# Reordering attention-tail work against the first attention quad in the self- and cross-attention steps (tensor and vector engine schedules)

A Trainium2 kernel in raw Bass, reviewed for correctness before it was run.

## The reference

~~~python
import numpy as np
import jax
import jax.numpy as jnp
def _softmax(x, axis=-1):
    return jax.nn.softmax(x, axis=axis)
def _gelu(x):
    return jax.nn.gelu(x, approximate=True)
def _silu(x):
    return jax.nn.silu(x)
def _sigmoid(x):
    return jax.nn.sigmoid(x)
def _layernorm(x, axis=-1, eps=1e-05):
    m = jnp.mean(x, axis=axis, keepdims=True)
    v = jnp.var(x, axis=axis, keepdims=True)
    return (x - m) / jnp.sqrt(v + eps)
def _scatter_add(tgt, idx, src, axis=0):
    return tgt.at[idx].add(src)
def _segment_sum(src, seg, n):
    return jax.ops.segment_sum(src, seg, n)
kernel_name = 'mk_xattn_seq_d2_seqx_r4_7d4b79'
def setup_inputs(seed: int=0):
    np.random.seed(seed)
    _w = jnp.asarray
    def _rec_inputs():
        import jax
        import jax.numpy as jnp
        _rk = jax.random.key(seed)
        x = 0.0003765 + 1 * jax.random.normal(jax.random.fold_in(_rk, 1), (8, 256, 256), jnp.float32)
        _lenS = 256 - jax.random.randint(jax.random.fold_in(_rk, 7), (8,), 0, max(1, 256 // 4) + 1, jnp.int32)
        _lenS2 = 256 - jax.random.randint(jax.random.fold_in(_rk, 8), (8,), 0, max(1, 256 // 4) + 1, jnp.int32)
        _ctx_1024P = jax.random.normal(jax.random.fold_in(_rk, 11), (8, 16, 256), jnp.float32)
        _ctx_1024c = jax.random.dirichlet(jax.random.fold_in(_rk, 511), 0.3 * jnp.ones((16,), jnp.float32), (8, 256))
        _ctx_1024t = jnp.einsum('bsk,bkd->bsd', _ctx_1024c, _ctx_1024P)
        _ctx_1024t = _ctx_1024t * jax.lax.rsqrt(jnp.mean(jnp.square(_ctx_1024t)) + 1e-12) * 0.953939
        ctx_1024 = -0.000292821 + 1.00034 * (_ctx_1024t + 0.3 * jax.random.normal(jax.random.fold_in(_rk, 611), (8, 256, 256), jnp.float32))
        _validS = jnp.arange(256)[None, :] < _lenS[:, None]
        _validS2 = jnp.arange(256)[None, :] < _lenS2[:, None]
        _causal = jnp.tril(jnp.ones((256, 256), dtype=bool))
        mask_BxS_bf1 = jnp.ones((8, 256), dtype=bool)
        return (x, ctx_1024, mask_BxS_bf1)
    x, ctx_1024, mask_BxS_bf1 = _rec_inputs()
    def _L0_xattn_setup():
        import jax, jax.numpy as jnp
        import numpy as np
        EMB = 256
        HEADS = 16
        EPS = 1e-06
        key = jax.random.key(seed)
        ks = jax.random.split(key, 12)
        B, S, D = (2, 512, EMB)
        scale = 1.0 / np.sqrt(D)
        inp = {'v': jax.random.normal(ks[0], (B, S, D), jnp.float32), 'k': jax.random.normal(ks[1], (B, S, D), jnp.float32), 'q': jax.random.normal(ks[2], (B, S, D), jnp.float32), 'Wv': jax.random.normal(ks[3], (D, D), jnp.float32) * scale, 'bv': jnp.zeros((D,), jnp.float32), 'Wk': jax.random.normal(ks[4], (D, D), jnp.float32) * scale, 'bk': jnp.zeros((D,), jnp.float32), 'Wq': jax.random.normal(ks[5], (D, D), jnp.float32) * scale, 'bq': jnp.zeros((D,), jnp.float32), 'Wo': jax.random.normal(ks[6], (D, D), jnp.float32) * scale, 'bo': jnp.zeros((D,), jnp.float32), 'gamma': jnp.ones((D,), jnp.float32), 'beta': jnp.zeros((D,), jnp.float32)}
        return inp
    _L0_xattn_all = _L0_xattn_setup()
    _L0_xattn_in = {k: v for k, v in _L0_xattn_all.items() if k in ('Wv', 'bv', 'Wk', 'bk', 'Wq', 'bq', 'Wo', 'bo', 'gamma', 'beta')}
    del _L0_xattn_all
    def _L1_xattn_setup():
        import jax, jax.numpy as jnp
        import numpy as np
        D = 256
        H = 16
        DH = D // H
        FF = 4 * D
        EPS = 1e-05
        def masked_softmax(scores, mask=None):
            e = jnp.exp(jnp.clip(scores, -50.0, 50.0))
            if mask is not None:
                e = jnp.where(mask, e, 0.0)
            d = jnp.sum(e, axis=-1, keepdims=True)
            d = jnp.where(d <= 0.0, 1.0, d)
            return e / d
        def mha(q_in, k_in, v_in, wq, wk, wv, wo, mask=None):
            B = q_in.shape[0]
            q = (q_in @ wq).reshape(B, -1, H, DH).transpose(0, 2, 1, 3)
            k = (k_in @ wk).reshape(B, -1, H, DH).transpose(0, 2, 1, 3)
            v = (v_in @ wv).reshape(B, -1, H, DH).transpose(0, 2, 1, 3)
            scores = jnp.einsum('bhqd,bhkd->bhqk', q, k) / DH ** 0.5
            if mask is not None:
                mask = mask[:, None, :, None]
            attn = masked_softmax(scores, mask)
            out = jnp.einsum('bhqk,bhkd->bhqd', attn, v)
            out = out.transpose(0, 2, 1, 3).reshape(B, -1, D)
            return out @ wo
        def layer_norm(x, g, b):
            mu = jnp.mean(x, axis=-1, keepdims=True)
            var = jnp.mean(jnp.square(x - mu), axis=-1, keepdims=True)
            return (x - mu) / jnp.sqrt(var + EPS) * g + b
        key = jax.random.key(seed)
        ks = jax.random.split(key, 16)
        s = 0.02
        inp = {'main_seq': jax.random.normal(ks[0], (2, 512, D), jnp.float32), 'condition_seq': jax.random.normal(ks[1], (2, 128, D), jnp.float32), 'mask': jnp.ones((2, 512), dtype=bool), 'sa_wq': jax.random.normal(ks[2], (D, D), jnp.float32) * s, 'sa_wk': jax.random.normal(ks[3], (D, D), jnp.float32) * s, 'sa_wv': jax.random.normal(ks[4], (D, D), jnp.float32) * s, 'sa_wo': jax.random.normal(ks[5], (D, D), jnp.float32) * s, 'ca_wq': jax.random.normal(ks[6], (D, D), jnp.float32) * s, 'ca_wk': jax.random.normal(ks[7], (D, D), jnp.float32) * s, 'ca_wv': jax.random.normal(ks[8], (D, D), jnp.float32) * s, 'ca_wo': jax.random.normal(ks[9], (D, D), jnp.float32) * s, 'w1': jax.random.normal(ks[10], (D, FF), jnp.float32) * s, 'b1': jnp.zeros((FF,), jnp.float32), 'w2': jax.random.normal(ks[11], (FF, D), jnp.float32) * s, 'b2': jnp.zeros((D,), jnp.float32), 'g1': jnp.ones((D,), jnp.float32), 'be1': jnp.zeros((D,), jnp.float32), 'g2': jnp.ones((D,), jnp.float32), 'be2': jnp.zeros((D,), jnp.float32), 'g3': jnp.ones((D,), jnp.float32), 'be3': jnp.zeros((D,), jnp.float32)}
        return inp
    _L1_xattn_all = _L1_xattn_setup()
    _L1_xattn_in = {k: v for k, v in _L1_xattn_all.items() if k in ('sa_wq', 'sa_wk', 'sa_wv', 'sa_wo', 'ca_wq', 'ca_wk', 'ca_wv', 'ca_wo', 'w1', 'b1', 'w2', 'b2', 'g1', 'be1', 'g2', 'be2', 'g3', 'be3')}
    del _L1_xattn_all
    return {'x': x, 'ctx_1024': ctx_1024, 'mask_BxS_bf1': mask_BxS_bf1, 'L0_xattn_Wv': _L0_xattn_in['Wv'], 'L0_xattn_bv': _L0_xattn_in['bv'], 'L0_xattn_Wk': _L0_xattn_in['Wk'], 'L0_xattn_bk': _L0_xattn_in['bk'], 'L0_xattn_Wq': _L0_xattn_in['Wq'], 'L0_xattn_bq': _L0_xattn_in['bq'], 'L0_xattn_Wo': _L0_xattn_in['Wo'], 'L0_xattn_bo': _L0_xattn_in['bo'], 'L0_xattn_gamma': _L0_xattn_in['gamma'], 'L0_xattn_beta': _L0_xattn_in['beta'], 'L1_xattn_sa_wq': _L1_xattn_in['sa_wq'], 'L1_xattn_sa_wk': _L1_xattn_in['sa_wk'], 'L1_xattn_sa_wv': _L1_xattn_in['sa_wv'], 'L1_xattn_sa_wo': _L1_xattn_in['sa_wo'], 'L1_xattn_ca_wq': _L1_xattn_in['ca_wq'], 'L1_xattn_ca_wk': _L1_xattn_in['ca_wk'], 'L1_xattn_ca_wv': _L1_xattn_in['ca_wv'], 'L1_xattn_ca_wo': _L1_xattn_in['ca_wo'], 'L1_xattn_w1': _L1_xattn_in['w1'], 'L1_xattn_b1': _L1_xattn_in['b1'], 'L1_xattn_w2': _L1_xattn_in['w2'], 'L1_xattn_b2': _L1_xattn_in['b2'], 'L1_xattn_g1': _L1_xattn_in['g1'], 'L1_xattn_be1': _L1_xattn_in['be1'], 'L1_xattn_g2': _L1_xattn_in['g2'], 'L1_xattn_be2': _L1_xattn_in['be2'], 'L1_xattn_g3': _L1_xattn_in['g3'], 'L1_xattn_be3': _L1_xattn_in['be3']}
def reference(x, ctx_1024, mask_BxS_bf1, L0_xattn_Wv, L0_xattn_bv, L0_xattn_Wk, L0_xattn_bk, L0_xattn_Wq, L0_xattn_bq, L0_xattn_Wo, L0_xattn_bo, L0_xattn_gamma, L0_xattn_beta, L1_xattn_sa_wq, L1_xattn_sa_wk, L1_xattn_sa_wv, L1_xattn_sa_wo, L1_xattn_ca_wq, L1_xattn_ca_wk, L1_xattn_ca_wv, L1_xattn_ca_wo, L1_xattn_w1, L1_xattn_b1, L1_xattn_w2, L1_xattn_b2, L1_xattn_g1, L1_xattn_be1, L1_xattn_g2, L1_xattn_be2, L1_xattn_g3, L1_xattn_be3):
    import jax
    import jax.numpy as jnp
    def _L0_xattn_ref(v, k, q, Wv, bv, Wk, bk, Wq, bq, Wo, bo, gamma, beta):
        import jax, jax.numpy as jnp
        import numpy as np
        EMB = 256
        HEADS = 16
        EPS = 1e-06
        B, S, D = q.shape
        H = HEADS
        d = D // H
        def split_heads(x):
            return x.reshape(B, S, H, d).transpose(0, 2, 1, 3)
        V = split_heads(v @ Wv + bv)
        K = split_heads(k @ Wk + bk)
        Q = split_heads(q @ Wq + bq)
        scores = jnp.einsum('bhqd,bhkd->bhqk', Q, K) / jnp.sqrt(jnp.float32(d))
        attn = jax.nn.softmax(scores, axis=-1)
        ctx = jnp.einsum('bhqk,bhkd->bhqd', attn, V)
        ctx = ctx.transpose(0, 2, 1, 3).reshape(B, S, D)
        out = ctx @ Wo + bo + q
        mu = jnp.mean(out, axis=-1, keepdims=True)
        var = jnp.var(out, axis=-1, keepdims=True)
        return gamma * (out - mu) * jax.lax.rsqrt(var + EPS) + beta
    def _L1_xattn_ref(main_seq, condition_seq, mask, sa_wq, sa_wk, sa_wv, sa_wo, ca_wq, ca_wk, ca_wv, ca_wo, w1, b1, w2, b2, g1, be1, g2, be2, g3, be3):
        import jax, jax.numpy as jnp
        import numpy as np
        D = 256
        H = 16
        DH = D // H
        FF = 4 * D
        EPS = 1e-05
        def masked_softmax(scores, mask=None):
            e = jnp.exp(jnp.clip(scores, -50.0, 50.0))
            if mask is not None:
                e = jnp.where(mask, e, 0.0)
            d = jnp.sum(e, axis=-1, keepdims=True)
            d = jnp.where(d <= 0.0, 1.0, d)
            return e / d
        def mha(q_in, k_in, v_in, wq, wk, wv, wo, mask=None):
            B = q_in.shape[0]
            q = (q_in @ wq).reshape(B, -1, H, DH).transpose(0, 2, 1, 3)
            k = (k_in @ wk).reshape(B, -1, H, DH).transpose(0, 2, 1, 3)
            v = (v_in @ wv).reshape(B, -1, H, DH).transpose(0, 2, 1, 3)
            scores = jnp.einsum('bhqd,bhkd->bhqk', q, k) / DH ** 0.5
            if mask is not None:
                mask = mask[:, None, :, None]
            attn = masked_softmax(scores, mask)
            out = jnp.einsum('bhqk,bhkd->bhqd', attn, v)
            out = out.transpose(0, 2, 1, 3).reshape(B, -1, D)
            return out @ wo
        def layer_norm(x, g, b):
            mu = jnp.mean(x, axis=-1, keepdims=True)
            var = jnp.mean(jnp.square(x - mu), axis=-1, keepdims=True)
            return (x - mu) / jnp.sqrt(var + EPS) * g + b
        a = mha(main_seq, main_seq, main_seq, sa_wq, sa_wk, sa_wv, sa_wo, mask)
        x = layer_norm(main_seq + a, g1, be1)
        a = mha(x, condition_seq, condition_seq, ca_wq, ca_wk, ca_wv, ca_wo, None)
        x = layer_norm(x + a, g2, be2)
        ff = jax.nn.gelu(x @ w1 + b1, approximate=False) @ w2 + b2
        x = layer_norm(x + ff, g3, be3)
        return x
    x = _L0_xattn_ref(ctx_1024, ctx_1024, x, L0_xattn_Wv, L0_xattn_bv, L0_xattn_Wk, L0_xattn_bk, L0_xattn_Wq, L0_xattn_bq, L0_xattn_Wo, L0_xattn_bo, L0_xattn_gamma, L0_xattn_beta)
    x = _L1_xattn_ref(x, ctx_1024, mask_BxS_bf1, L1_xattn_sa_wq, L1_xattn_sa_wk, L1_xattn_sa_wv, L1_xattn_sa_wo, L1_xattn_ca_wq, L1_xattn_ca_wk, L1_xattn_ca_wv, L1_xattn_ca_wo, L1_xattn_w1, L1_xattn_b1, L1_xattn_w2, L1_xattn_b2, L1_xattn_g1, L1_xattn_be1, L1_xattn_g2, L1_xattn_be2, L1_xattn_g3, L1_xattn_be3)
    return x
_drawn_inputs = setup_inputs
def setup_inputs(seed=0):
    import zlib
    import numpy as np
    out = dict(_drawn_inputs(seed))
    spreads = {'L0_xattn_bv': (0.0, 0.1),
     'L0_xattn_bk': (0.0, 0.8),
     'L0_xattn_bq': (0.0, 0.394),
     'L0_xattn_bo': (0.0, 0.1),
     'L0_xattn_gamma': (1.0, 0.2),
     'L0_xattn_beta': (0.0, 0.1),
     'L1_xattn_b1': (0.0, 0.1),
     'L1_xattn_b2': (0.0, 0.1),
     'L1_xattn_g1': (1.0, 0.2),
     'L1_xattn_be1': (0.0, 0.1),
     'L1_xattn_g2': (1.0, 0.2),
     'L1_xattn_be2': (0.0, 0.1),
     'L1_xattn_g3': (1.0, 0.2),
     'L1_xattn_be3': (0.0, 0.1)}
    factors = {'L1_xattn_sa_wq': 8.0, 'L1_xattn_sa_wk': 8.0, 'L1_xattn_ca_wq': 8.0, 'L1_xattn_ca_wk': 8.0}
    for name, (base, spread) in spreads.items():
        noise = np.random.default_rng([zlib.crc32(name.encode()), seed]).standard_normal(out[name].shape)
        drawn = base * np.exp(spread * noise) if base else spread * noise
        out[name] = jnp.asarray(drawn.astype(out[name].dtype))
    for name, factor in factors.items():
        out[name] = (out[name] * factor).astype(out[name].dtype)
    return out
~~~

## The kernel before

This version passed the check below.

Parts that the change does not touch are left out, as marked.

~~~python
from contextlib import ExitStack
import numpy as np
import concourse.bass as bass
from concourse import mybir
F32 = mybir.dt.float32
F32R = mybir.dt.float32r
BF16 = mybir.dt.bfloat16
U8 = mybir.dt.uint8
ACT = mybir.ActivationFunctionType
ALU = mybir.AluOpType
AX_X = mybir.AxisListType.X
P = 128
B, S, D = 8, 256, 256
H = 16
DH = D // H
FF = 4 * D
T = S // P
KT = D // P
SCALE = float(DH) ** -0.5
Q_PARTS = (0, 0, 0, 1, 1, 2)
K_PARTS = (0, 1, 2, 0, 1, 0)
ROWS = DH * len(Q_PARTS)
MAX_ROW = ROWS
NPART = 3
QUADS = H // 4
PASSES = ((0, 0), (0, 1), (1, 0))
CLIP_LO, CLIP_HI = float(np.exp(np.float32(-50.0))), float(np.exp(np.float32(50.0)))
# ... lines 28 to 104 left out
def attention(nc, m, phases, first_needed, now, ffn):
    L0, self_attn, cross1 = phases
    NTAIL = 4
    NM = T * H // 2
    PACK = 16 * len(Q_PARTS)
    with ExitStack() as ctx:
        def sem(n):
            return ctx.enter_context(nc.semaphore(n))
# ... lines 113 to 249 left out
        def _(pe):
# ... lines 251 to 319 left out
                for i in range(2):
                    last = mm(m.ps_scores[:, 2 + u % 2, i * S:(i + 1) * S],
                              m.qp[par][0:ROWS, h0 + i, t * P:(t + 1) * P], m.kp[par][0:ROWS, h0 + i, :])
                last.then_inc(max_full, 1)
            def transpose_max(b):
                pe.wait_ge(max_parts, b + 1)
                out = m.ps_scores[:, 2, 0:P].bitcast(BF16)
                for t in range(T):
                    last = nc.tensor.transpose(out[:, t * P:(t + 1) * P],
                                               m.mparts[:, t].rearrange("p c h -> p (c h)"), m.ident_b[:])
                last.then_inc(maxT_full, 1)
            def attend(ph, b, par, quad):
                if ph.l0:
                    pe.wait_ge(exp_done, ph.scores(b) + 4 * (quad + 1))
                else:
                    pe.wait_ge(clip_done, ph.clip(b) + 2 * (quad + 1))
                if quad == 0:
                    in_place(ph, b, "v")
                after(pe, acc_out, ph.g(b) * QUADS + quad - 1)
                for kt in range(T):
                    for j in range(4):
                        last = mm(m.ps_acc[32 * j:32 * j + 32, (quad % 2) * S:(quad % 2 + 1) * S],
                                  m.vaug[par][:, kt, 4 * quad + j, :], m.probs[quad % 2][:, j, kt, :], kt, T)
                last.then_inc(acc_full, 1)
            def tail_bank(ph, b, i):
                after(pe, tail_free, ph.g(b) * NTAIL + i)
            def context_rows(ph, b, half):
                tail_bank(ph, b, half)
                pe.wait_ge(acc_out, ph.g(b) * QUADS + 2 * half + 2)
                for t in range(T):
                    for q2 in range(2):
                        at = (t * 2 + q2) * P
                        last = nc.tensor.transpose(m.ps_tail[:, at:at + P],
                                                   m.acc[:, 2 * half + q2, t * P:(t + 1) * P], m.ident_f[:])
                last.then_inc(tail_full, 1)
            def context_back(ph, b):
                tail_bank(ph, b, 2)
                pe.wait_ge(norm_done, ph.g(b) * 2 + 2)
                for t in range(T):
                    for k in range(KT):
                        last = nc.tensor.transpose(m.ps_tail[:, k * S + t * P:k * S + (t + 1) * P],
                                                   m.ctx[:, t, k * P:(k + 1) * P], m.ident_f[:])
                last.then_inc(tail_full, 1)
            def project_out(ph, b):
                tail_bank(ph, b, 3)
                for t in range(T):
                    rows = slice(t * P, (t + 1) * P)
                    last = product(m.ps_tail[:, t * D:(t + 1) * D], lambda k: m.ctxT[:, k, rows],
                                   lambda k: ph.w["o"][:, k, :], False)
                last.then_inc(tail_full, 1)
            pe.wait_ge(ident_ready, 1)
            transpose_inputs(L0, 0)
            pe.wait_ge(first_in, 16 * len(first_needed))
            for b in range(2):
                if b:
                    transpose_inputs(L0, b)
                project_qk(L0, b, "q")
                if b == 0:
                    pe.wait_ge(now_in, 16 * len(now))
                project_qk(L0, b, "k")
                if b == 0:
                    project_v(L0, b)
            pe.wait_ge(ones_ready, 1)
            max_scores(0, 0, 0)
            max_scores(0, 0, 1)
            project_v(L0, 1)
            for u in range(2, NM):
                max_scores(0, 0, u)
            transpose_max(0)
            def step_l0(ph, b, par, first, last):
                front, old = front_target(ph, b, last), tail_target(ph, b, first)
                def maxima(*units):
                    for u in units if not last else ():
                        max_scores(b + 1, 1 - par, u)
                def heads(*units):
                    for u in units:
                        scores(ph, b, par, u)
                if last:
                    ph.next.weights_split(pe)
                if old:
                    context_rows(*old, 0)
                    attend(*old, 1 - par, QUADS - 1)
                if not (first or last):
                    project_v(ph, b + 1)
                heads(0)
                if old:
                    context_rows(*old, 1)
                heads(1)
                if front:
                    transposes(*front, "x")
                heads(2)
                if front and not front[0].own_kv:
                    transposes(*front, "c")
                heads(3)
                if front:
                    project_qk(*front, "q")
                heads(4)
                if old:
                    context_back(*old)
                attend(ph, b, par, 0)
                if front:
                    project_qk(*front, "k")
                heads(5)
                maxima(0, 1)
                heads(6)
                maxima(2)
                heads(7)
                maxima(3)
                attend(ph, b, par, 1)
                maxima(4, 5)
                for u in range(8, 12):
                    heads(u)
                    maxima(u - 2)
                attend(ph, b, par, 2)
                if last:
                    project_v(*front)
                maxima(10, 11)
                heads(12)
                maxima(12)
                heads(13)
                maxima(13)
                heads(14)
                maxima(14, 15)
                if old:
                    project_out(*old)
                heads(15)
                if not last:
                    transpose_max(b + 1)
                if first:
                    ph.all_loaded(pe)
            def step_l1(ph, b, par, first, last):
                front, old = front_target(ph, b, last), tail_target(ph, b, first)
                if last and ph.next:
                    ph.next.weights_split(pe)
                if front:
                    transposes(*front, "x")
                scores(ph, b, par, 0)
                context_rows(*old, 0)
                scores(ph, b, par, 1)
                attend(*old, 1 - par, QUADS - 1)
                if front and not front[0].own_kv:
                    transposes(*front, "c")
                scores(ph, b, par, 2)
                if front:
                    project_qk(*front, "q")
                context_rows(*old, 1)
                attend(ph, b, par, 0)
                scores(ph, b, par, 3)
                if front:
                    project_qk(*front, "k")
                context_back(*old)
                scores(ph, b, par, 4)
                if front:
                    project_v(*front)
                attend(ph, b, par, 1)
                scores(ph, b, par, 5)
                project_out(*old)
                scores(ph, b, par, 6)
                attend(ph, b, par, 2)
                scores(ph, b, par, 7)
            for ph in phases:
                over_batch(pe, lambda *at: (step_l0 if ph.l0 else step_l1)(ph, *at))
            pe.wait_ge(exp_done, ph.scores(B))
            ffn.transposes(pe, 0)
            ffn.weights_split(pe)
            context_rows(ph, B - 1, 0)
            attend(ph, B - 1, (B - 1) % 2, QUADS - 1)
            ffn.up(pe, 0, 0, True)
            context_rows(ph, B - 1, 1)
            ffn.up(pe, 0, 1, True)
            context_back(ph, B - 1)
            ffn.up(pe, 0, 2, True)
            project_out(ph, B - 1)
            pe.wait_ge(acc_out, ph.g(B) * QUADS)
            ffn.down(pe, 0, 0, True)
            for f in range(3, ffn.FT):
                if f == ffn.FT - 1:
                    ffn.transposes(pe, 1)
                ffn.up(pe, 0, f, True)
                ffn.down(pe, 0, f - ffn.LAG, True)
            ffn.products(pe)
        @block.scalar
        def _(act):
            def evac_T(ph, b, job):
                act.wait_ge(front_full, ph.at(b, job))
                dst = ph.xT if job == "x" else ph.cT
                high = dst[:, 0] if job == ph.split else dst[:]
                nc.scalar.copy(high.rearrange("p k n -> p (k n)"), m.ps_front[:, ph.bank[job]]
                               ).then_inc(T_high if job == ph.split else front_free[ph.bank[job]], 1)
            def high_part(ph, b, job):
                parts, packed = (m.qs, q_packed) if job == "q" else (m.ks, k_packed)
                act.wait_ge(front_full, ph.at(b, job))
                after(act, packed, ph.g(b) * PACK)
                if ph.l0:
                    for mt in range(KT):
                        last = nc.scalar.activation(parts[:, 0, mt, :],
                                                    m.ps_front[:, ph.bank[job], mt * S:(mt + 1) * S],
                                                    ACT.Identity, bias=ph.w["b" + job][:, mt:mt + 1])
                else:
                    last = nc.scalar.copy(parts[:, 0].rearrange("p m n -> p (m n)"), m.ps_front[:, ph.bank[job]])
                last.then_inc(part_h, 1)
            def evac_v(ph, b, par):
                act.wait_ge(front_full, ph.at(b, "v"))
                nc.scalar.copy(m.vaug[par][:, :, :, 0:DH],
                               m.ps_front[:, ph.bank["v"]].rearrange("p (t h d) -> p t h d", t=T, h=H)
                               ).then_inc(front_free[ph.bank["v"]], 1)
            def exp(ph, b, u):
                act.wait_ge(scores_full, ph.scores(b) + u + 1)
                quad, at = u * ph.heads // 4, u * ph.heads % 4
                after(act, acc_full, ph.g(b) * QUADS + quad - 1)
                bank = (u % 2) * ph.heads
                out = m.probs[quad % 2][:, at:at + ph.heads].rearrange("p h t n -> p h (t n)")
                nc.scalar.activation(out, m.ps_scores[:, bank:bank + ph.heads, :], ACT.Exp,
                                     scale=SCALE).then_inc(exp_done, 1)
            def evac_acc(ph, b, quad):
                act.wait_ge(acc_full, ph.g(b) * QUADS + quad + 1)
                after(act, tail_full, ph.g(b) * NTAIL - NTAIL + 1 + quad // 2)
                nc.scalar.copy(m.acc[:, quad, :], m.ps_acc[:, (quad % 2) * S:(quad % 2 + 1) * S]).then_inc(acc_out, 1)
            def evac_ctxT(ph, b):
                act.wait_ge(tail_full, ph.g(b) * NTAIL + 3)
                nc.scalar.copy(m.ctxT[:].rearrange("p k n -> p (k n)"), m.ps_tail[:]).then_inc(tail_free, 1)
            def evac_maxT(b):
                act.wait_ge(maxT_full, b + 1)
                after(act, max_packed, b * 16)
                nc.scalar.copy(m.maxT[:], m.ps_scores[:, 2, 0:P].bitcast(BF16)[0:NPART * H, :]
                               ).then_inc(maxT_out, 1)
            def evac_inputs(ph, b):
                evac_T(ph, b, "x")
                if not ph.own_kv:
                    evac_T(ph, b, "c")
            for b in range(2):
                evac_inputs(L0, b)
                if b == 0:
                    act.wait_ge(first_in, 16 * len(first_needed))
                high_part(L0, b, "q")
                if b == 0:
                    act.wait_ge(now_in, 16 * len(now))
                high_part(L0, b, "k")
            evac_maxT(0)
            def step_l0(ph, b, par, first, last):
                front, old = front_target(ph, b, last), tail_target(ph, b, first)
                if old:
                    evac_acc(*old, QUADS - 1)
                exp(ph, b, 0)
                exp(ph, b, 1)
                if front:
                    evac_T(*front, "x")
                exp(ph, b, 2)
                if front and not front[0].own_kv:
                    evac_T(*front, "c")
                exp(ph, b, 3)
                if front:
                    high_part(*front, "q")
                exp(ph, b, 4)
                if old:
                    evac_ctxT(*old)
                evac_acc(ph, b, 0)
                if front:
                    high_part(*front, "k")
                for u in range(5, 8):
                    exp(ph, b, u)
                evac_acc(ph, b, 1)
                for u in range(8, 12):
                    exp(ph, b, u)
                evac_acc(ph, b, 2)
                if last:
                    evac_v(*front, 0)
                for u in range(12, H):
                    exp(ph, b, u)
                if not last:
                    evac_maxT(b + 1)
            def step_l1(ph, b, par, first, last):
                front, old = front_target(ph, b, last), tail_target(ph, b, first)
                if front:
                    evac_T(*front, "x")
                exp(ph, b, 0)
                exp(ph, b, 1)
                evac_acc(*old, QUADS - 1)
                if front and not front[0].own_kv:
                    evac_T(*front, "c")
                exp(ph, b, 2)
                if front:
                    high_part(*front, "q")
                evac_acc(ph, b, 0)
                exp(ph, b, 3)
                if front:
                    high_part(*front, "k")
                evac_ctxT(*old)
                exp(ph, b, 4)
                if front:
                    evac_v(*front, target_parity(ph, par, last))
                if ph is self_attn and isinstance(b, int):
# ... lines 612 to 629 left out
        def _(dve):
# ... lines 631 to 647 left out
                                                   parts[:, 0].rearrange("p m n -> p (m n)"), ALU.subtract)
                last.then_inc(part_r, 1)
                dve.wait_ge(part_r, ph.g(b) * 2 + i + 1)
                dve.sem_inc(front_free[ph.bank[job]], 1)
                nc.vector.tensor_copy(parts[:, 1], m.rest[i][:]).then_inc(part_m, 1)
            def low_T(ph, b, job):
                if job == ph.split:
                    dst = ph.xT if job == "x" else ph.cT
                    dve.wait_ge(T_high, ph.halves(b))
                    nc.vector.tensor_tensor(dst[:, 1].rearrange("p k n -> p (k n)"), m.ps_front[:, ph.bank[job]],
                                            dst[:, 0].rearrange("p k n -> p (k n)").bitcast(F32),
                                            ALU.subtract).then_inc(front_free[ph.bank[job]], 1)
            def evac_v(ph, b, par):
                dve.wait_ge(front_full, ph.at(b, "v"))
                nc.vector.tensor_tensor(
                    m.vaug[par][:, :, :, 0:DH],
                    m.ps_front[:, ph.bank["v"]].rearrange("p (t h d) -> p t h d", t=T, h=H),
                    ph.w["bv"][:].rearrange("p t (h d) -> p t h d", h=H), ALU.add
                ).then_inc(front_free[ph.bank["v"]], 1)
            def row_max(b, u):
                dve.wait_ge(max_full, b * NM + u + 1)
                if u == 0:
                    after(dve, max_parts, b)
                t, h0 = u // (H // 2), 2 * (u % (H // 2))
                nc.vector.reduce_max(m.rmax[:, t, h0:h0 + 2],
                                     m.ps_scores[:, 2 + u % 2, :].rearrange("p (h n) -> p h n", h=2),
                                     AX_X).then_inc(max_done, 1)
            def split_max(b):
                maxc.start(b * 3)
                dve.wait_ge(max_done, b * NM + NM)
                after(dve, maxT_full, b)
                hp, mp, lp = (m.mparts[:, :, c, :] for c in range(NPART))
                maxc.link(nc.vector.tensor_scalar(hp, m.rmax[:], -1.0, None, ALU.mult))
                maxc.link(nc.vector.scalar_tensor_tensor(m.rrest[:], m.rmax[:], -1.0, hp, ALU.mult, ALU.subtract))
                maxc.link(nc.vector.tensor_copy(mp, m.rrest[:]))
                nc.vector.tensor_tensor(lp, m.rrest[:], mp, ALU.subtract).then_inc(max_parts, 1)
            def clip(ph, b, u):
                dve.wait_ge(exp_done, ph.scores(b) + u + 1)
                quad, at = u // 2, 2 * (u % 2)
                p = m.probs[quad % 2][:, at:at + 2].rearrange("p h t n -> p (h t n)")
                nc.vector.tensor_scalar(p, p, CLIP_LO, CLIP_HI, ALU.max, ALU.min).then_inc(clip_done, 1)
            def normalise(ph, b, half):
                norm.start(ph.norm(b) + half * ph.norm_steps)
                dve.wait_ge(tail_full, ph.g(b) * NTAIL + half + 1)
                if half == 0:
                    after(dve, tail_full, ph.g(b) * NTAIL - 1)
                rowsT = m.ps_tail[:].rearrange("p (t h c) -> p t h c", t=T, c=32)
                den = rowsT[:, :, :, DH]
                shape = (P, T, H // 2)
                if ph.masked:
                    keep = m.maskf[:, bass.ds(b, 1), :].rearrange("p a t -> p (a t)")
                    keep = keep.rearrange("p (t o) -> p t o", o=1).to_broadcast(shape)
                    norm.link(nc.vector.tensor_tensor(m.den[:], den, keep, ALU.mult))
                    norm.link(nc.vector.scalar_tensor_tensor(m.den2[:], m.den[:], 0.0, m.den[:],
                                                             ALU.is_le, ALU.add))
                    norm.link(nc.vector.reciprocal(m.rden[:], m.den2[:]))
                    norm.link(nc.vector.tensor_tensor(m.rden2[:], m.rden[:], keep, ALU.mult))
                    rden = m.rden2
                else:
                    norm.link(nc.vector.tensor_copy(m.den[:], den))
                    norm.link(nc.vector.reciprocal(m.rden[:], m.den[:]))
                    rden = m.rden
                out = m.ctx[:, :, half * P:(half + 1) * P].rearrange("p t (h d) -> p t h d", d=DH)
                nc.vector.tensor_tensor(
                    out, rowsT[:, :, :, 0:DH],
                    rden[:].rearrange("p t (h o) -> p t h o", o=1).to_broadcast((P, T, H // 2, DH)),
                    ALU.mult).then_inc(norm_done, 1)
                dve.wait_ge(norm_done, ph.g(b) * 2 + half + 1)
                dve.sem_inc(tail_free, 1)
            def add_and_stats(ph, b):
                tail.start(ph.g(b) * 2)
                dve.wait_ge(tail_full, ph.g(b) * NTAIL + 4)
                if ph.l0:
                    dve.wait_ge(resid_ready, b + 1)
                else:
                    dve.wait_ge(r_in, ph.g(b) * 16 + 16)
                after(dve, xn_done, ph.g(b))
                nc.vector.tensor_tensor(m.y[:].rearrange("p t d -> p (t d)"), m.ps_tail[:],
                                        m.rin[:].rearrange("p t d -> p (t d)"), ALU.add).then_inc(y_done, 1)
                dve.wait_ge(y_done, ph.g(b) + 1)
                dve.sem_inc(tail_free, 1)
                nc.vector.bn_stats(m.stats[:, 0, :], m.y[:, 0, :])
                tail.link(nc.vector.bn_stats(m.stats[:, 1, :], m.y[:, 1, :]))
                dve.sem_inc(stats_seen, 1)
                nc.vector.bn_aggr(m.mv[:, 0, :], m.stats[:, 0, :])
                tail.link(nc.vector.bn_aggr(m.mv[:, 1, :], m.stats[:, 1, :]))
                dve.sem_inc(var_done, 1)
            def scale_rows(ph, b):
                dve.wait_ge(rstd_done, ph.g(b) + 1)
                after(dve, xo_done, ph.g(b))
                for t in range(T):
                    last = nc.vector.tensor_scalar(m.xn[:, t, :], m.y[:, t, :], m.mv[:, t, 0:1],
                                                   m.rstd[:, t:t + 1], ALU.subtract, ALU.mult)
                last.then_inc(xn_done, 1)
            nc.vector.memset(m.neg_half[:], -0.5)
            for eps, tile in m.eps.items():
                nc.vector.memset(tile[:], eps)
            nc.vector.memset(m.mparts[:], 0.0)
            for par in range(2):
                last = nc.vector.memset(m.vaug[par][:, :, :, DH:], 1.0)
            last.then_inc(consts_ready, 1)
            dve.wait_ge(consts_ready, 1)
            dve.wait_ge(mask_in, 16)
            nc.vector.tensor_copy(m.maskf[:], m.mask_u8[:]).then_inc(mask_ready, 1)
            dve.wait_ge(mask_ready, 1)
            dve.wait_ge(first_in, 16 * len(first_needed))
            lower_parts(L0, 0, "q")
            dve.wait_ge(now_in, 16 * len(now))
            lower_parts(L0, 0, "k")
            evac_v(L0, 0, 0)
            lower_parts(L0, 1, "q")
            row_max(0, 0)
            row_max(0, 1)
            lower_parts(L0, 1, "k")
            evac_v(L0, 1, 1)
            for u in range(2, NM):
                row_max(0, u)
            split_max(0)
            def step_l0(ph, b, par, first, last):
                front, old = front_target(ph, b, last), tail_target(ph, b, first)
                def maxima(start, end):
                    for u in range(start, end) if not last else ():
                        row_max(b + 1, u)
                if old:
                    normalise(*old, 0)
                if not (first or last):
                    evac_v(ph, b + 1, 1 - par)
                if old:
                    normalise(*old, 1)
                if front:
                    low_T(*front, "x")
                    lower_parts(*front, "q")
                maxima(0, 4)
                if front:
                    lower_parts(*front, "k")
                maxima(4, NM)
                if not last:
                    split_max(b + 1)
                if old:
                    add_and_stats(*old)
                    scale_rows(*old)
            def step_l1(ph, b, par, first, last):
                front, old = front_target(ph, b, last), tail_target(ph, b, first)
                if front:
                    low_T(*front, "x")
                normalise(*old, 0)
                clip(ph, b, 0)
                clip(ph, b, 1)
                if front and not front[0].own_kv:
                    low_T(*front, "c")
                if front:
                    lower_parts(*front, "q")
                normalise(*old, 1)
                clip(ph, b, 2)
                clip(ph, b, 3)
                if front:
                    lower_parts(*front, "k")
                clip(ph, b, 4)
                clip(ph, b, 5)
                add_and_stats(*old)
                clip(ph, b, 6)
                clip(ph, b, 7)
                scale_rows(*old)
            for ph in phases:
                over_batch(dve, lambda *at: (step_l0 if ph.l0 else step_l1)(ph, *at))
            normalise(ph, B - 1, 0)
            ffn.low_x(dve, 0)
            normalise(ph, B - 1, 1)
            ffn.split_h(dve, 0, 0, True)
            ffn.split_h(dve, 0, 1, True)
            add_and_stats(ph, B - 1)
            ffn.split_h(dve, 0, 2, True)
            scale_rows(ph, B - 1)
            for f in range(3, ffn.FT):
                ffn.split_h(dve, 0, f, True)
            ffn.rows(dve, stats_seen)
        @block.gpsimd
        def _(pool):
            tail = Chain(pool, pool_tail)
            def low_part(ph, b, job):
                parts, i = (m.qs, 0) if job == "q" else (m.ks, 1)
                pool.wait_ge(part_m, ph.g(b) * 2 + i + 1)
                nc.gpsimd.tensor_tensor(parts[:, 2], m.rest[i][:], parts[:, 1], ALU.subtract).then_inc(part_l, 1)
            def rstd(ph, b):
                tail.start(ph.g(b) * 2)
                pool.wait_ge(var_done, ph.g(b) + 1)
                tail.link(nc.gpsimd.tensor_tensor(m.vare[:], m.mv[:, :, 1], m.eps[ph.eps][:, 0:T], ALU.add))
                nc.gpsimd.tensor_tensor(m.rstd[:], m.vare[:], m.neg_half[:, 0:T], ALU.pow).then_inc(rstd_done, 1)
            def affine(ph, b):
                tail.start(ph.g(b) * 2 + 1)
                pool.wait_ge(xn_done, ph.g(b) + 1)
                tail.link(nc.gpsimd.tensor_tensor(m.xg[:], m.xn[:], ph.w["gamma"][:], ALU.mult))
                after(pool, x_stored, ph.g(b) * 16)
                nc.gpsimd.tensor_tensor(m.xo[:], m.xg[:], ph.w["beta"][:], ALU.add).then_inc(xo_done, 1)
            def split_weights(ph):
                ph.all_loaded(pool)
                for j, (raw, split) in enumerate(ph.staged):
                    nc.gpsimd.tensor_copy(split[:, 0], raw).then_inc(ph.w_high, 1)
                    pool.wait_ge(ph.w_high, j + 1)
                    nc.gpsimd.tensor_tensor(split[:, 1], raw, split[:, 0].bitcast(F32),
                                            ALU.subtract).then_inc(ph.w_low, 1)
            def residual(ph, b):
                pool.wait_ge(r_in, ph.g(b) * 16 + 16)
                nc.gpsimd.tensor_tensor(m.rin[:], m.rin[:], ph.w["bo"][:], ALU.add).then_inc(resid_ready, 1)
            nc.gpsimd.memset(m.ident_f[:], 0.0)
            nc.gpsimd.memset(m.ident_b[:], 0.0).then_inc(ident_filled, 1)
            pool.wait_ge(ident_filled, 1)
            for ident in (m.ident_f, m.ident_b):
                last = nc.gpsimd.affine_select(out=ident[:], in_=ident[:], compare_op=ALU.not_equal, fill=1.0,
                                               base=0, pattern=[[-1, P]], channel_multiplier=1)
            last.then_inc(ident_ready, 1)
            pool.wait_ge(ident_ready, 1)
            for par in range(2):
                last = nc.gpsimd.memset(m.kp[par][MAX_ROW:MAX_ROW + NPART], 1.0)
            last.then_inc(ones_ready, 1)
            pool.wait_ge(ones_ready, 1)
            pool.wait_ge(consts_ready, 1)
            for b in range(2):
                low_part(L0, b, "q")
                low_part(L0, b, "k")
            def step(ph, b, par, first, last):
                front, old = front_target(ph, b, last), tail_target(ph, b, first)
                if front:
                    low_part(*front, "q")
                    low_part(*front, "k")
                if ph is self_attn and isinstance(b, int):
                    ffn.low_weights(pool, ffn.QUARTER_AT.index(b))
                if old:
                    rstd(*old)
                    affine(*old)
                if ph.l0:
                    residual(ph, b)
                if ph.l0 and isinstance(b, int) and b < 2:
                    split_weights(phases[1 + b])
            for ph in phases:
                ph.all_loaded(pool)
                over_batch(pool, lambda *at: step(ph, *at))
            ffn.weights_split(pool)
            ffn.residual(pool, 0)
            rstd(ph, B - 1)
            affine(ph, B - 1)
            ffn.norm(pool)
class Ffn:
    LAG = 2
    RING = LAG + 1
    PAIR = 2
    NT = PAIR * T
    FT = FF // P
    NSTEP = B // PAIR
    def __init__(self, nc, m, x_src, out, w):
        self.nc, self.m, self.x_src, self.out, self.w = nc, m, x_src, out, w
        self.name, self.loads, self.loaded = "ffn", [], None
    def all_loaded(self, engine):
        engine.wait_ge(self.loaded, 16 * len(self.loads))
    def semaphores(self, sem):
        self.x_in = sem("ffn_x_in")
        self.w_high, self.w_low = sem("ffn_w_high"), sem("ffn_w_low")
        self.xT_full = sem("ffn_xT_full")
        self.x_high, self.x_low = sem("ffn_x_high"), sem("ffn_x_low")
        self.up_full = sem("ffn_up_full")
        self.gelu_done = sem("ffn_gelu_done")
        self.h_high, self.h_low = sem("ffn_h_high"), sem("ffn_h_low")
        self.down_done = sem("ffn_down_done")
        self.y_done = sem("ffn_y_done")
        self.resid_ready = sem("ffn_resid_ready")
        self.stats_done = sem("ffn_stats_done")
        self.var_done = sem("ffn_var_done")
        self.vare_done = sem("ffn_vare_done")
        self.rstd_done = sem("ffn_rstd_done")
        self.xn_done = sem("ffn_xn_done")
        self.xg_done = sem("ffn_xg_done")
        self.xo_done = sem("ffn_xo_done")
        self.stored = sem("ffn_stored")
    def steps(self, engine, step):
        step(0, True, False)
        with engine.Fori(1, self.NSTEP - 1) as i:
            step(i, False, False)
        step(self.NSTEP - 1, False, True)
    def tok(self, dram, i):
        return dram[bass.ds(i * self.PAIR, self.PAIR)].rearrange("a (t p) d -> p (a t) d", p=P)
    QUARTER_AT = (0, 1, B - 2, B - 1)
    def quarter(self, c):
        w = self.m.f_w[c // 2]
        raw = self.m.f_staged[c][:].rearrange("p a n -> p (a n)")
        if c < 2:
            return raw, w[:, 0, c % 2], w[:, 1, c % 2]
        return raw, w[:, 0, c % 2].rearrange("p a n -> p (a n)"), w[:, 1, c % 2].rearrange("p a n -> p (a n)")
    def high_weights(self, act, c):
        raw, high, _ = self.quarter(c)
        self.all_loaded(act)
        self.nc.scalar.copy(high, raw).then_inc(self.w_high, 1)
    def low_weights(self, pool, c):
        raw, high, low = self.quarter(c)
        pool.wait_ge(self.w_high, c + 1)
# ... lines 942 to 1134 left out
def build(nc, a, out):
    with ExitStack() as ctx:
        def sb(name, shape, dt=F32):
            return ctx.enter_context(nc.sbuf_tensor(name, shape, dt))
# ... lines 1139 to 1165 left out
        m.ps_scores = ctx.enter_context(nc.psum_tensor("ps_scores", [P, 4, 512], F32))
        m.ps_acc = ctx.enter_context(nc.psum_tensor("ps_acc", [P, 512], F32))
        m.ps_front = ctx.enter_context(nc.psum_tensor("ps_front", [P, 2, 512], F32))
        m.ps_down = m.ps_acc[:], m.ps_front[:, 0]
        m.ps_tail = ctx.enter_context(nc.psum_tensor("ps_tail", [P, 512], F32))
        x1 = nc.dram_tensor("x_after_l0", (B, S, D), F32, kind="Internal").ap()
        x2 = nc.dram_tensor("x_after_self", (B, S, D), F32, kind="Internal").ap()
        x3 = nc.dram_tensor("x_after_cross", (B, S, D), F32, kind="Internal").ap()
# ... lines 1174 to 1232 left out
        with ExitStack() as packed:
            m.qp, m.kp = ([packed.enter_context(nc.sbuf_tensor(f"{n}_packed{i}", [P, H, S], BF16))
# ... lines 1235 to 1243 left out
_INS = ["x", "ctx_1024", "mask_BxS_bf1",
# ... lines 1245 to 1250 left out
_BY_HEAD_PAIR = ("L0_xattn_Wq", "L0_xattn_bq", "L0_xattn_Wk", "L0_xattn_bk",
                 "L1_xattn_sa_wq", "L1_xattn_sa_wk", "L1_xattn_ca_wq", "L1_xattn_ca_wk")
def kernel(**inputs):
# ... lines 1254 to 1259 left out
    for name in _INS:
# ... lines 1261 to 1268 left out
        args[name] = nc.dram_tensor(f"in_{name}", v.shape, _mybir.dt.from_np(v.dtype), kind="ExternalInput").ap()
    out = nc.dram_tensor("out_0", (B, S, D), F32, kind="ExternalOutput").ap()
# ... lines 1271 to 1274 left out
~~~

## The change

In the steps of the self-attention and cross-attention phases, the change gives the current batch's first value product priority over the previous batch's remaining tail work. The tensor engine issues `attend(ph, b, par, 0)` before it transposes the second half of the old context rows. The vector engine clips the first two score units before it normalises the old batch's first half. The aim is to shorten the path from scores through exp and clip to the value product, and to stop the tensor engine waiting on a normalisation it does not yet need.

~~~diff
--- before.py
+++ after.py
@@ -461,10 +461,10 @@
                     transposes(*front, "c")
                 scores(ph, b, par, 2)
                 if front:
                     project_qk(*front, "q")
+                attend(ph, b, par, 0)
                 context_rows(*old, 1)
-                attend(ph, b, par, 0)
                 scores(ph, b, par, 3)
                 if front:
                     project_qk(*front, "k")
                 context_back(*old)
@@ -789,11 +789,11 @@
             def step_l1(ph, b, par, first, last):
                 front, old = front_target(ph, b, last), tail_target(ph, b, first)
                 if front:
                     low_T(*front, "x")
-                normalise(*old, 0)
                 clip(ph, b, 0)
                 clip(ph, b, 1)
+                normalise(*old, 0)
                 if front and not front[0].own_kv:
                     low_T(*front, "c")
                 if front:
                     lower_parts(*front, "q")
~~~

## The check

The check is the build for the chip, then a run in the instruction-level simulator with its race detector on. The run must end, and the outputs must be finite and agree with the reference within bounds. The ways it can end:

A. it passes
B. a data race: two accesses to the same memory (SBUF, PSUM or DRAM) that nothing orders, a PSUM bank conflict among them
C. a semaphore race: a wait that different increments can meet, or an increment or clear that is not ordered with a wait and can change what the wait sees
D. deadlock or hang: instructions wait on each other for ever, whether the build finds the cycle, the simulator stops, or the run times out
E. NaN or inf turns up in an output or on the way
F. wrong values: finite, but they differ from the reference by more than the check allows
G. a read of memory that was never written or still holds another tile's data, or an access out of bounds
H. the build refuses the kernel: no space, an operand or instruction that the hardware rules do not allow, or a check of the builder such as low-precision accumulation
I. the chip stops the program with an error

## The review, before the run

Let G = `ph.g(b)`. The old batch then has index G-1, across phase boundaries too.

**Deadlock.** The new vector order is `low_T x`, `clip 0`, `clip 1`, `normalise(old, 0)`. The clips need exp 0 and exp 1. Those need scores 0 and 1, which the tensor engine issues before anything that waits on `normalise(old, 0)`. The moved `attend` needs `clip_done` at `ph.clip(b) + 2` and `acc_out` at 4G-1, and neither depends on `context_rows(old, 1)`. `evac_acc(old, 3)` and `evac_acc(ph, 0)` need only `acc_full` and `tail_full` counts already on their way. No cycle is visible.

**Semaphore counts.** The orders within `acc_full` (old quad 3, then new quad 0), `tail_full` (halves 0, 1, back, out), `norm_done` and `clip_done` are unchanged. Every threshold keeps its meaning.

**SBUF reuse.**
- `probs[0]`: exp waits for `acc_full` at 4G-1, so old quad 2 has been read. Safe.
- `m.acc`: new quads 0 and 1 overwrite slots 0:2 after `context_rows(old, 0)`. New quad 2 waits for `tail_full` at 4(G-1)+2, which is `context_rows(old, 1)`. Safe.
- `m.ctx` and `m.den`: the order within `normalise` is unchanged. Safe.
- `ps_tail`: `tail_bank` still guards every use. Safe.

**`ps_acc`, the place that deserves the least trust.** It is `[P, 512]` F32, which is exactly one 2 KiB bank. Even quads use columns 0:256 and odd quads use 256:512. The Trainium skill's PSUM page says that tensor-engine writes and scalar-engine reads must be ordered per bank and 32-partition quadrant, and that disjoint columns still collide. `attend` writes all four quadrants, and `evac_acc` reads all 128 partitions.

`attend`'s own guard is `after(pe, acc_out, ph.g(b) * QUADS + quad - 1)`. For quad 0 this is 4G-1, meaning old quad 2 has been evacuated. That protects the columns being overwritten. It says nothing about `evac_acc(old, 3)`, which raises `acc_out` to 4G and reads the other half of the same bank.

The order against that read has to come from elsewhere:
- Before the change, `context_rows(*old, 1)` preceded `attend`. It waits for `acc_out` at 4(G-1)+2+2 = 4G, which is exactly the evacuation of old quad 3. The move removes this edge.
- The `clip_done` wait reaches back through clip 1 to exp 1. The scalar queue runs `exp(ph, b, 1)` and then `evac_acc(*old, QUADS - 1)`, so the evacuation comes after the event waited for.
- `scores 2` reuses the banks of unit 0, so it should need only exp 0.
- `project_qk(*front, "q")` needs x's evacuated copy, with its high and low parts where x is split. The scalar engine's `evac_T x` precedes exp 0, and `low_T x` leads the vector step. In the last cross step there is no `front` at all.

So nothing visible orders `evac_acc(old, 3)` reading columns 256:512 before `attend(ph, b, 0)` writes columns 0:256. This recurs in every `step_l1`, starting with self-attention batch 0.

The other visible quads keep a full edge. In `step_l1`, quad 1 waits through clip 3 for exp 3, which follows `evac_acc(ph, 0)` on the scalar queue. In `step_l0`, `evac_acc(old, 3)` precedes exp 0 and quad 0 waits for exp 3.

**Timing.** The evacuation may finish during clip 1, so real overlap could be small. A detector working from semaphore order still reports the pair.

**Numerics.** The operands and the accumulation groups are unchanged. Old quad 3's group has closed before new quad 0 starts, so cleared written-bits lose no partial sum. The finite values should match.

**Build.** There are no new shapes, tiles or allocations.

Chances: A 0.13, B 0.80, C 0.01, D 0.03, E 0.005, F 0.01, G 0.005, H 0.005, I 0.005.

Forecast: B

## The result

The version failed with a data race.

~~~text
PsumBankConflict: PSUM bank conflict (core 0): PE WRITE(ps_acc) and the earlier Activation READ(ps_acc) both use PSUM bank 4, partitions 0-31, and nothing orders them: the earlier instruction is Activation instruction #230 and engine PE is only synchronized with Activation instructions through #229. Two engines may not access one 2048-byte PSUM bank within the same 32-partition quadrant at the same time, reads included and whether or not their bytes overlap (here partitions 0-127 on Activation and 0-31 on PE): the bank is one single-ported RAM per partition and the hardware does not arbitrate. On trn2 the NEFF runs to completion and NRT reports TRAINIUM_NC_ERROR_TYPE_PSUM_COLLISION (NRT_EXEC_COMPLETED_WITH_ERR, code 1004), a colliding read can return corrupted data and a colliding Activation or DVE write is mostly dropped; measured for every pairing of a PE write, an Activation read or write and a DVE read or write in one block, clean across quadrants and across banks. Order the two with a semaphore wait, or put them on different banks. (neuron-cc's scheduler fences such pairs, in a pass concourse does not run; Tile serializes the accesses to each PSUM bank.)
Prior Instruction I-5799 : ACT TensorCopy wait:S[tail_full]>=26 out=[dt.float32@acc_set+768:[[1024, 128], [1, 256]]] in=[dt.float32@ps_acc_set+256:[[512, 128], [1, 256]]]  update:S[acc_out]++1
Current Instruction I-2532 :  PE Matmult wait:S[acc_out]>=31 out=[dt.float32@ps_acc_set:[[512, 32], [1, 256]]] in=[dt.float32@probs0_set:[[2048, 128], [1, 256]], dt.float32@v_ones0_set:[[1024, 128], [1, 32]]] start_tensor_calc=True stop_tensor_calc=False tile_size=(128, 32) tile_position=(0, 0) 
~~~

## The repair

A later version passed the same check. Against the failing version:

~~~diff
--- before.py
+++ after.py
@@ -329,19 +329,19 @@
                                                m.mparts[:, t].rearrange("p c h -> p (c h)"), m.ident_b[:])
                 last.then_inc(maxT_full, 1)
             def attend(ph, b, par, quad):
                 if ph.l0:
                     pe.wait_ge(exp_done, ph.scores(b) + 4 * (quad + 1))
                 else:
                     pe.wait_ge(clip_done, ph.clip(b) + 2 * (quad + 1))
                 if quad == 0:
                     in_place(ph, b, "v")
-                after(pe, acc_out, ph.g(b) * QUADS + quad - 1)
+                after(pe, acc_out, ph.g(b) * QUADS + quad)
                 for kt in range(T):
                     for j in range(4):
                         last = mm(m.ps_acc[32 * j:32 * j + 32, (quad % 2) * S:(quad % 2 + 1) * S],
                                   m.vaug[par][:, kt, 4 * quad + j, :], m.probs[quad % 2][:, j, kt, :], kt, T)
                 last.then_inc(acc_full, 1)
             def tail_bank(ph, b, i):
                 after(pe, tail_free, ph.g(b) * NTAIL + i)
             def context_rows(ph, b, half):
                 tail_bank(ph, b, half)
~~~

## Why

**The bank.** `m.ps_acc` is `[P, 512]` F32, which is 2048 bytes per partition, or one PSUM bank. Even quads use columns 0:256 and odd quads use 256:512. The two halves share no bytes but do share the bank. The rule in the message applies "reads included and whether or not their bytes overlap".

**The two accesses, decoded.**
- The earlier one is the scalar engine's copy from `ps_acc_set+256` to `acc_set+768`, which is slot 3 of `m.acc`. It is therefore `evac_acc` for quad 3. Its wait is `ph.g(b) * NTAIL - NTAIL + 1 + quad // 2`. With quad 3 this is 4G' - 2, and 26 gives G' = 7.
- The current one is a matmul with `wait:S[acc_out]>=31`. The guard in `attend` is `ph.g(b) * QUADS + quad - 1`. Among quads 0 to 3, 31 fits only quad 0, with G = 8.

The pair is therefore quad 0 of one batch against quad 3 of the batch before it. If `ph.g` counts the eight batches of each phase in turn, this is the first self-attention step against the last batch of L0. The body of `ph.g` is left out.

**Why nothing orders them.** `acc_out` rises by one per `evac_acc`. A value of 31 means that old quad 2 has been copied out, which frees columns 0:256. The copy of old quad 3 is what raises it to 32.

Before the change, `context_rows(*old, 1)` stood in front of `attend(ph, b, par, 0)` on the tensor engine. It waits for `ph.g(b) * QUADS + 2 * half + 2` at the old batch, which is 7·4 + 4 = 32. That wait supplied the missing order by accident. The change moves `attend` ahead of it.

The remaining `clip_done` wait reaches clip 1 and through it `exp(ph, b, 1)`. The scalar program has `exp(ph, b, 1)` and then `evac_acc(*old, QUADS - 1)`. This fits the message, in which PE is synchronised through Activation #229 and the read is #230. That #229 is this exp is inferred from the code order.

**The vector-engine hunk is not the cause.** `normalise(*old, 0)` waits for the first half's context rows, and of the old batch's quads those need only 0 and 1. With it in front of the clips or behind them, `clip_done` gives no order against the copy of old quad 3. No run shows the two hunks separately.

**The repair.** One line changes: the guard becomes `ph.g(b) * QUADS + quad`. For the failing pair it now asks for 8·4 = 32, so old quad 3's copy must finish before the matmul starts. In general, quad n now waits for quad n-1's evacuation, and that serialises the bank in this direction. The other direction was already held by `acc_full` in `evac_acc`.

This is a cure and does not merely silence the check, because it raises a real semaphore wait so that it covers the access that was named. Both reorderings stay in place. The old `- 1` treated the halves as a double buffer, which is right for bytes and wrong for a bank. That weakness predates the change and was covered by other waits.

**Not settled.** The output names one conflict, so it does not show whether later `step_l1` trips had the same one. The code suggests they did. It also does not show what the stricter wait costs in time.

## On a chip

Yes, if the copy and the matmul overlap in time: the run ends with status 1004 and the colliding read can return wrong data. This rests on the Trainium skill's PSUM page and on the tool message; whether they overlap in practice is not shown, because the evacuation may be finished by the time clip 1 completes.

## The review in hindsight

The review was right and named the same pair of accesses. The deciding step was to test the guard against the bank instead of the bytes: "That protects the columns being overwritten. It says nothing about `evac_acc(old, 3)`". It then asked which other wait had supplied the order and found that the move "removes this edge", at `acc_out` 4G. The tool's 31 against the needed 32 is that arithmetic with G = 8.

One gap is real. In listing the edges that might still order the pair, it passed over `in_place(ph, b, "v")`, which also stands in front of quad 0's matmuls. Its body is left out. If it waits for the value evacuation, as its argument suggests, the code shown closes it for the failing trip: the scalar engine's `evac_v(*front, 0)` runs in the step before, so a wait on it cannot cover a later copy.

## What to carry to other kernels

When two halves of one PSUM bank serve as a double buffer, a guard that frees only the half being overwritten is too weak by itself. A tensor-engine write must also be ordered, in both directions, against another engine's reads and writes of the other half in the same 32-partition quadrants. When a change moves an instruction ahead of another on the same engine, list the waits of the one it passes and check whether any of them was the only order for the moved one's buffers. Put the needed wait in the function that makes the access, so that this order does not depend on its neighbours.
